# A change to a kernel

A Trainium2 kernel in raw Bass. Each change is traced through the code before it is run; then its result is given, and at the end why.

## The inputs

From the reference program:

~~~python
kernel_name = 'mk_xattn_seq_d1_seqx_r4_64a91f'
~~~

The reference program's inputs, by name, type and shape:

~~~text
x: float32 [16, 112, 320]
ctx_2048: float32 [16, 375, 512]
fside_S_0: float32 [112]
L0_xattn_W_q: float32 [320, 320]
L0_xattn_W_k: float32 [512, 320]
L0_xattn_W_v: float32 [512, 320]
L0_xattn_W_k_ip: float32 [512, 320]
L0_xattn_W_v_ip: float32 [512, 320]
L0_xattn_W_out: float32 [320, 320]
L0_xattn_b_out: float32 [320]
~~~

## The kernel

This version passes the check below. Parts that the changes do not touch are left out, as marked.

~~~python
import concourse.bass as bass
from concourse import mybir
from concourse.alu_op_type import AluOpType as ALU
from contextlib import ExitStack
F32 = mybir.dt.float32
F16 = mybir.dt.float16
ACT = mybir.ActivationFunctionType
AX = mybir.AxisListType
B, S, C = 16, 112, 320
T, E = 375, 512
NIP = 4
TX = T - NIP
H = 20
DH = C // H
P = 128
EC = E // P
CC = (C + P - 1) // P
CR = C - (CC - 1) * P
TC = T // 3
NT = 3
TROWS = [min(TC, TX - i * TC) for i in range(NT)]
NG = C // 32
HH = H // 2
VW = DH + 1 + NIP
OW = HH * 2 * VW
HALF_W = OW + HH * NIP
# ... lines 27 to 31 left out
NM = 10
PIECE_Q, PIECES_K, PIECES_V, PIECES_G = 0, (1, 2, 3), (4, 5, 9), (6, 7, 8)
PIECE_TURN_G = PIECES_G[-1]
TURNED_G = 160
# ... lines 36 to 44 stand in the diff
SOFT_AT = {(2, 0): 0, (2, 1): 1, (2, 2): 2, (3, 0): 3,
           (8, 0): 4, (8, 1): 5, (8, 2): 6, (9, 0): 7, (9, 1): 8, (9, 2): 9,
           (11, 0): 10, (11, 1): 11, (11, 2): 12, (12, 0): 13}
# ... lines 48 to 55 left out
T_PAD = NT * P
def channels(j):
    return P if j < CC - 1 else CR
class Batch:
    def __init__(self, n, odd, pair):
        self.n, self.odd, self.pair = n, odd, pair
    def next(self):
# ... lines 63 to 69 stand in the diff
        def sb(name, shape, dt=F32):
            return stack.enter_context(nc.sbuf_tensor(name, shape, dt))
        def ps(name, shape):
            return stack.enter_context(nc.psum_tensor(name, shape, F32))
        def sem(name):
            return stack.enter_context(nc.semaphore(name))
        ident = sb("ident", [P, P])
# ... lines 77 to 81 left out
        bias_sb = sb("bias_sb", [S, C])
        wq_sb = sb("wq_sb", [P, CC, CC * P])
        wo_sb = sb("wo_sb", [P, CC, C])
        wq_hi = sb("wq_hi", [P, CC, CC * P], F16)
        wq_lo = sb("wq_lo", [P, CC, CC * P], F16)
        wo_hi = sb("wo_hi", [P, CC, C], F16)
        wo_lo = sb("wo_lo", [P, CC, C], F16)
        w_raw = sb("w_raw", [P, EC, 4, C])
        w_hi = sb("w_hi", [P, EC, 2, C], F16)
        w_lo = sb("w_lo", [P, EC, 2, C], F16)
        wk_last = sb("wk_last", [P, EC, 2, CR], F16)
        ip_rows = sb("ip_rows", [B * NIP, E])
        ip_sq = sb("ip_sq", [B * NIP, E])
        ip_norm = sb("ip_norm", [B * NIP, 4])
        minus_half = sb("minus_half", [P, H])
        ip_diag = sb("ip_diag", [B * NIP, B * NIP])
        ip_inv = sb("ip_inv", [S, NIP, B])
        ip_T = sb("ip_T", [P, EC, B * NIP])
        kip_hi = sb("kip_hi", [P, CC, NIP, B], F16)
# ... lines 101 to 108 stand in the diff
        x_hi = sb("x_hi", [P, CC, S], F16)
        x_lo = sb("x_lo", [P, CC, S], F16)
        k_hi = sb("k_hi", [P, CC, T], F16)
        k_lo = sb("k_lo", [P, CC, T], F16)
        q_hi = sb("q_hi", [P, CC, 2, S_PAD], F16)
        q_lo = sb("q_lo", [P, CC, 2, S_PAD], F16)
        k_st = [sb(f"k_st{i}", [P, NG, T], F16) for i in range(2)]
        q_st = [sb(f"q_st{i}", [P, NG, 2, S_PAD], F16) for i in range(2)]
        gram_hi = [sb(f"gram_hi{i}", [TC, NT, TX], F16) for i in range(2)]
        gram_lo = [sb(f"gram_lo{i}", [TC, NT, TX], F16) for i in range(2)]
        gram_2hi = sb("gram_2hi", [TC, 2, TX], F16)
        val = [sb(f"val{i}", [TC, NT, H, 2 * VW], F16) for i in range(2)]
        low = sb("low", [S, 4])
        prob = sb("prob", [S, 4, T])
        pT_hi = sb("pT_hi", [TC, 2, NT, S_PAD], F16)
        pT_lo = sb("pT_lo", [TC, 2, NT, S_PAD], F16)
        prob_16 = sb("prob_16", [S, 2, TX], F16)
        dual = sb("dual", [S, 2, TX])
        quad_junk = sb("quad_junk", [S, 2, TX])
# ... lines 128 to 132 left out
        fused = sb("fused", [S, H, NIP])
        fmax = sb("fmax", [S, 3, H])
        fexp = sb("fexp", [S, H, NIP])
        fprob = sb("fprob", [S, H, NIP])
        fprob_T = sb("fprob_T", [H * NIP, S])
        text_out = sb("text_out", [S, C])
# ... lines 139 to 141 left out
        out_sb = sb("out_sb", [S, C])
        ps_score = [ps(f"ps_score{i}", [P, 512]) for i in range(2)]
        ps_pT = ps("ps_pT", [P, 512])
        ps_gram = [ps(f"ps_gram{i}", [P, 512]) for i in range(2)]
        ps_val = ps("ps_val", [P, 512])
        ps_prep = ps("ps_prep", [P, 512])
        ps_light = ps("ps_light", [P, 512])
        s_w = [sem(f"s_w{i}") for i in range(4)]
# ... lines 150 to 156 stand in the diff
        s_store = sem("s_store")
        s_zero, s_const, s_qmask, s_wsplit_hi, s_wsplit_lo = (sem(n) for n in ("s_zero", "s_const", "s_qmask", "s_wsplit_hi", "s_wsplit_lo"))
        s_wk_last = sem("s_wk_last")
# ... lines 160 to 166 stand in the diff
        s_prob_16, s_dual = sem("s_prob_16"), sem("s_dual")
        s_gram, s_val, s_quad, s_half = sem("s_gram"), sem("s_val"), sem("s_quad"), sem("s_half")
        s_ahead = sem("s_ahead")
        s_vals, s_chain, s_soft, s_rn = sem("s_vals"), sem("s_chain"), sem("s_soft"), sem("s_rn")
# ... lines 171 to 177 stand in the diff
                eng.wait_ge(s, value)
        def all_batches(eng, body, tail):
            pairs = B // 2
            body(Batch(0, 0, 0), True, True, False)
            body(Batch(1, 1, 0), True, True, True)
            with eng.Fori(1, pairs - 1) as i:
                body(Batch(2 * i, 0, i), True, True, True)
                body(Batch(2 * i + 1, 1, i), True, True, True)
            body(Batch(B - 2, 0, pairs - 1), True, False, True)
            body(Batch(B - 1, 1, pairs - 1), False, False, True)
            tail(Batch(B, 0, pairs))
        def load_rows(eng, dst, src, s):
            eng.dma_start(dst[:, 0:CC - 1, 0:C], src[0:(CC - 1) * P, :].rearrange("(c p) n -> p c n", p=P)).then_inc(s, 16)
            eng.dma_start(dst[0:CR, CC - 1, 0:C], src[(CC - 1) * P:C, :]).then_inc(s, 16)
        def load_context_weight(eng, i):
            eng.dma_start(w_raw[:, :, i, :], (w_k, w_v, w_k_ip, w_v_ip)[i].rearrange("(c p) n -> p c n", p=P)).then_inc(s_w[i], 16)
# ... lines 194 to 197 left out
            return restack(q_st[odd], (q_hi, q_hi, q_lo, q_lo), terms)
        def k_restack(odd, terms):
            return restack(k_st[odd], (k_hi, k_lo, k_hi, k_lo), terms)
# ... lines 201 to 212 stand in the diff
                for dst, src in q_restack(a.odd, q_terms):
                    sp.dma_start(dst, src).then_inc(s_qst[a.odd], 16)
                sp.wait_ge(s_prep_lo, NM * a.n + PIECES_K[-1] + 1)
                sp.wait_ge(s_kip, a.n + 1)
# ... lines 217 to 223 stand in the diff
                vip_view = scratch.rearrange("(n b) c -> n b c", n=NIP)
# ... lines 225 to 236 stand in the diff
            load_ctx(Batch(1, 1, 0))
            load_context_weight(sp, 3)
            sp.dma_start(bias_sb[:, :], b_out.partition_broadcast(S)).then_inc(s_small, 16)
            sp.dma_start(mask_sb[:, :], mask.rearrange("(s a) -> s a", a=1)).then_inc(s_small, 16)
            sp.wait_ge(s_const, 3)
            stack_kq(Batch(0, 0, 0), (0, 1), (0, 1, 2))
            load_rows(sp, wo_sb, w_out, s_wo)
            def body(b, prepare, turning, finishing):
                if turning:
                    load_ctx(b.next().next())
                    load_x(b.next().next())
                if isinstance(b.n, int) and b.n == 0:
                    spread_v_ip()
                if prepare:
                    stack_kq(b.next())
# ... lines 252 to 259 stand in the diff
            last.then_inc(s_zero, 1)
            nc.gpsimd.memset(ident[:, :], 0.0)
            nc.gpsimd.memset(head_rows[:, :, :], 1.0).then_inc(s_fill, 1)
            pool.wait_ge(s_fill, 1)
            nc.gpsimd.affine_select(out=ident[:, :], in_=ident[:, :], compare_op=ALU.not_equal, fill=1.0,
# ... lines 265 to 270 left out
            for t_ in (*text_hi, *text_lo):
                nc.gpsimd.memset(t_[:, :, T:T_PAD], 0.0)
# ... lines 273 to 282 left out
            nc.gpsimd.memset(attn[:, C:CC * P], 0.0)
            nc.gpsimd.memset(prob[:, :, TX:T], 0.0)
            for v in val:
                nc.gpsimd.memset(v[:, :, :, DH:DH + 1], 1.0)
                nc.gpsimd.memset(v[:, :, :, VW + DH:VW + DH + 1], 0.0)
            nc.gpsimd.memset(vip_diag[:, :, :], 0.0).then_inc(s_pool_set, 1)
# ... lines 289 to 301 stand in the diff
            nc.gpsimd.tensor_tensor(ip_norm[:, 2:3], ip_norm[:, 1:2], minus_half[0:B * NIP, 0:1], ALU.pow).then_inc(s_pool_set, 1)
            pool.wait_ge(s_small, 32)
            residual(Batch(0, 0, 0))
            def duals(b, h):
                g = H * b.n + h
                pool.wait_ge(s_prob_16, g + 1)
                reached(pool, s_quad, g - 1)
                nc.gpsimd.tensor_tensor(dual[:, h % 2, :], prob[:, h % 4, 0:TX], prob_16[:, h % 2, :], ALU.subtract).then_inc(s_dual, 1)
            def sum_values(f, half):
                pool.wait_ge(s_half, 2 * f.n + half + 1)
                o = half_sb[f.odd][:, half, 0:OW].rearrange("s (h w) -> s h w", w=2 * VW)
                return nc.gpsimd.tensor_tensor(vals[:, half * HH:(half + 1) * HH, :], o[:, :, 0:VW], o[:, :, VW:2 * VW], ALU.add)
# ... lines 314 to 317 left out
            def end(f, step, ahead=False):
                if step == VALS_STEP:
                    reached(pool, s_text_out, f.n)
                    reached(pool, s_soft, SOFT * (f.n - 1) + SOFT_ARGS)
# ... lines 322 to 327 left out
                if step == TEXT_OUT_STEP:
                    pool.wait_ge(s_vals, f.n + 1)
                    reached(pool, s_fin_ev, NF * f.n)
                    nc.gpsimd.tensor_tensor(text_out[:, :].rearrange("s (h d) -> s h d", d=DH), vals[:, :, 0:DH],
                                            rsum[:, :].unsqueeze(2).to_broadcast([S, H, DH]), ALU.mult).then_inc(s_text_out, 1)
            duals(Batch(0, 0, 0), 0)
            def body(b, prepare, turning, finishing):
                for h in range(H):
                    if h + 1 < H:
                        duals(b, h + 1)
                    elif prepare:
# ... lines 339 to 344 stand in the diff
                        sum_values(b, 0).then_inc(s_ahead, 1)
                    if not prepare and h in AHEAD_POW_STEPS:
                        pool.wait_ge(s_ahead, 1 + SOFT_NORMS)
                        inverse_roots(AHEAD_POW_STEPS.index(h))
                    if prepare and h == K_IP_STEP:
                        batch_k_ip(b.next())
                    if prepare and h == RESIDUAL_STEP:
                        residual(b.next())
# ... lines 353 to 357 left out
        def _(pe):
            def split3(dst, parts_l, parts_r, chunks):
                n, total = 0, 3 * chunks
                for c in range(chunks):
                    for a, b_ in ((0, 0), (0, 1), (1, 0)):
                        last = nc.tensor.matmul(dst, parts_l(a, c), parts_r(b_, c), start=(n == 0), stop=(n == total - 1))
# ... lines 364 to 397 stand in the diff
                    j = k - PIECES_K[0]
                    m = channels(j)
                    if j < CC - 1:
                        last = split3(bank[:, 0:TX], lambda h_, e: w[h_][:, e, 0, j * P:(j + 1) * P],
                                      lambda h_, e: text[h_][:, e, 0:TX], EC)
                    else:
                        if isinstance(a.n, int) and a.n == 0:
                            pe.wait_ge(s_wk_last, 2)
                        for e in range(EC):
                            nc.tensor.matmul(bank[:, 0:TX], wk_last[:, e, :, :].rearrange("p a c -> p (a c)"), text[0][:, e, 0:TX],
                                             start=(e == 0), stop=(e == EC - 1), skip_group_check=True)
                            last = nc.tensor.matmul(bank[0:m, 0:TX], wk_last[:, e, 0, :], text[1][:, e, 0:TX],
                                                    start=False, stop=(e == EC - 1), skip_group_check=True)
                elif k == PIECE_Q:
                    for j in range(CC):
                        last = split3(bank[:, j * S:(j + 1) * S], lambda h_, c: (wq_hi, wq_lo)[h_][0:channels(c), c, j * P:(j + 1) * P],
                                      lambda h_, c: (x_hi, x_lo)[h_][0:channels(c), c, :], CC)
                elif k in PIECES_G:
                    i = k - PIECES_G[0]
                    m, n0 = TROWS[i], i * TC
                    hi, lo = text
                    if k == PIECE_TURN_G:
                        g, blocks = gram_hi[a.odd], bank[:, TURNED_G:G_DIAG].bitcast(F16)
                        for n, (r0, c0) in enumerate(((0, 1), (0, 2), (1, 2))):
                            nc.tensor.transpose(blocks[0:TROWS[c0], n * P:n * P + TC], g[:, r0, c0 * TC:c0 * TC + TROWS[c0]], ident_16[0:TC, 0:TC])
                    for e in range(EC):
                        nc.tensor.matmul(bank[:, G_DIAG:G_DIAG + m], hi[:, e, n0:n0 + P], lo[:, e, n0:n0 + m],
                                         start=(e == 0), stop=(e == EC - 1))
# ... lines 426 to 434 left out
                last.then_inc(s_prep, 1)
            def scores(b, h):
                g = H * b.n + h
                if h == 0:
                    pe.wait_ge(s_kst[b.odd], 256 * (b.pair + 1))
                    pe.wait_ge(s_qst[b.odd], 256 * (b.pair + 1))
# ... lines 441 to 451 left out
            def products(b, h):
                g = H * b.n + h
                if h == 0:
                    pe.wait_ge(s_prep_lo, NM * (b.n + 1))
# ... lines 456 to 460 left out
                def gram_part(i):
                    hi = pT_hi[0:TROWS[i], h % 2, i, :]
# ... lines 463 to 467 left out
                def val_part(i):
# ... lines 469 to 471 left out
                    nc.tensor.matmul(ps_val[:, o:o + VW], pT_lo[0:r, h % 2, i, :], v[0:r, i, h, 0:VW], start=False,
                                     stop=(i == NT - 1), skip_group_check=True)
                if hh == 0:
                    for i in range(NT):
                        gram_part(i)
                    reached(pe, s_half, 2 * b.n + h // HH)
                    for i in range(NT):
                        val_part(i)
                else:
                    for i in range(NT):
                        gram_part(i)
                        val_part(i)
                nc.tensor.matmul(ps_val[:, OW + hh * NIP:OW + (hh + 1) * NIP], q_st[b.odd][:, h // 2, h % 2, :],
                                 k_st[b.odd][:, h // 2, TX:T], start=True, stop=True, skip_group_check=True).then_inc(s_val, 1)
            def finish(f, k):
                if k == 0:
                    pe.wait_ge(s_soft, SOFT * (f.n + 1))
                    last = nc.tensor.transpose(ps_light[0:H * NIP, 0:S], fprob[:, :, :].rearrange("s h n -> s (h n)"), ident[0:S, 0:S])
                elif k == 1:
                    pe.wait_ge(s_vip_in, 16 * H)
                    last = nc.tensor.matmul(ps_light[0:S, 0:C], fprob_T[:, :], vip_diag[:, f.n, :] if isinstance(f.n, int)
                                            else vip_diag[:, bass.ds(f.n, 1), :].rearrange("p a c -> p (a c)"), start=True, stop=True)
                elif k == 2:
                    for c in range(CC):
                        last = nc.tensor.transpose(ps_light[:, c * S:(c + 1) * S], attn[:, c * P:(c + 1) * P], ident[0:S, 0:S])
                else:
                    pe.wait_ge(s_wsplit_lo, 4)
# ... lines 499 to 528 stand in the diff
                make(start, k, SETUP_BANKS)
            pe.wait_ge(s_w[3], 16)
            for e in range(EC):
                last = nc.tensor.matmul(ps_val[0:64, 0:C], ip_T[:, e, :], w_raw[:, e, 3, :], start=(e == 0), stop=(e == EC - 1))
            last.then_inc(s_setup_pe, 1)
# ... lines 534 to 540 stand in the diff
            make(start, NM - 1, SETUP_BANKS)
# ... lines 542 to 550 stand in the diff
                    elif prepare:
                        scores(b.next(), h + 3 - H)
                    if h + 1 < H:
                        transposes(b, h + 1)
                    elif prepare:
                        transposes(b.next(), 0)
# ... lines 557 to 587 stand in the diff
                if k in PIECES_K:
                    j = k - PIECES_K[0]
                    if j == 0:
                        reached(act, s_kst[1 - a.odd], 256 * (a.last().pair + 1))
                    m = channels(j)
                    last = nc.scalar.activation(k_hi[0:m, j, 0:TX], bank[0:m, 0:TX], ACT.Copy, scale=1.0 / W_UP)
                elif k == PIECE_Q:
                    reached(act, s_qst[1 - a.odd], 256 * (a.last().pair + 1))
                    for e in range(2):
                        last = nc.scalar.activation(q_hi[:, :, e, 0:S], bank[:, 0:CC * S].rearrange("p (c s) -> p c s", s=S),
                                                    ACT.Copy, scale=q_mask[:, e:e + 1])
                elif k in PIECES_G:
                    i = k - PIECES_G[0]
                    m, n0 = TROWS[i], i * TC
                    if k == PIECE_TURN_G:
                        nc.scalar.activation(gram_hi[a.odd][:, 1, 0:TC], bank[0:TC, TURNED_G:G_DIAG].bitcast(F16)[:, 0:TC], ACT.Copy)
                    nc.scalar.activation(gram_hi[a.odd][0:m, i, n0:TX], bank[0:m, 0:TX - n0], ACT.Copy, scale=G_DOWN)
                    if i < NT - 1:
                        nc.scalar.activation(gram_2hi[0:m, i, n0 + m:TX], bank[0:m, m:TX - n0], ACT.Copy, scale=2 * G_DOWN)
                    last = nc.scalar.activation(val[a.odd][0:m, i, :, DH + 1:VW],
                                                bank[0:m, TX - n0:T - n0].unsqueeze(1).to_broadcast([m, H, NIP]), ACT.Copy, scale=G_DOWN)
                else:
                    i = PIECES_V.index(k)
                    m = TROWS[i]
                    if i == 0:
                        reached(act, s_val, H * (a.n - 1))
                    last = nc.scalar.activation(val[a.odd][0:m, i, :, 0:DH], bank[0:m, 0:C].rearrange("p (h d) -> p h d", d=DH),
                                                ACT.Copy, scale=1.0 / W_UP)
# ... lines 616 to 622 left out
            def probs_hi(b, h):
                g = H * b.n + h
                act.wait_ge(s_pT, g + 1)
                reached(act, s_val, g - 1)
                nc.scalar.activation(pT_hi[:, h % 2, :, 0:S], ps_pT[0:TC, 0:NT * S].rearrange("p (c s) -> p c s", s=S), ACT.Copy).then_inc(s_pT_hi, 1)
            def halve(b, h):
                g = H * b.n + h
                act.wait_ge(s_prob, g + 1)
                reached(act, s_dual, g - 1)
                nc.scalar.activation(prob_16[:, h % 2, :], prob[:, h % 4, 0:TX], ACT.Copy, scale=0.5).then_inc(s_prob_16, 1)
            def half_out(b, half):
                act.wait_ge(s_val, H * b.n + (half + 1) * HH)
                if half == 0:
                    reached(act, s_text_out, b.n - 1)
                    reached(act, s_soft, SOFT * (b.n - 2) + SOFT_ARGS)
                nc.scalar.activation(half_sb[b.odd][:, half, :], ps_val[0:S, 0:HALF_W], ACT.Copy).then_inc(s_half, 1)
            def fin_exp(f):
                act.wait_ge(s_soft, SOFT * f.n + SOFT_ARGS)
                reached(act, s_soft, SOFT * f.n)
                nc.scalar.activation(fexp[:, :, :], fused[:, :, :], ACT.Exp).then_inc(s_fin_exp, 1)
            def attn_out(f):
                act.wait_ge(s_fin, NF * f.n + 3)
                nc.scalar.activation(attn_hi[:, :, :].rearrange("p c s -> p (c s)"), ps_light[:, 0:CC * S], ACT.Copy).then_inc(s_attn_hi, 1)
            def store(f):
                act.wait_ge(s_fin_ev, NF * (f.n + 1))
                act.dma_start(out[f.n, :, :], out_sb[:, :]).then_inc(s_store, 16)
            act.wait_ge(s_zero, 1)
            load_rows(act, wq_sb, w_q, s_wq)
            load_context_weight(act, 0)
            start = Batch(0, 0, 0)
            def split_weight(hi, raw, s, loads):
# ... lines 654 to 660 stand in the diff
            act.wait_ge(s_qmask, 1)
            for k in (PIECE_Q, *PIECES_K):
# ... lines 663 to 669 stand in the diff
            exps(start, 1)
            make_hi(start, NM - 1, SETUP_BANKS)
# ... lines 672 to 675 left out
            def body(b, prepare, turning, finishing):
                for h in range(H):
                    if h + 1 < H:
                        probs_hi(b, h + 1)
                    elif prepare:
# ... lines 681 to 688 stand in the diff
                        exps(b, h + 3)
                    elif prepare:
                        exps(b.next(), h + 3 - H)
# ... lines 692 to 695 left out
                    elif prepare:
                        halve(b.next(), 0)
                    if finishing and h == EXP_STEP + (0 if prepare else SOFT_LATER):
                        fin_exp(b.last())
                    if finishing and h == H - 1:
                        store(b.last())
            def tail(b):
# ... lines 703 to 705 left out
                act.wait_ge(s_store, 16 * B)
            all_batches(act, body, tail)
        @block.vector
        def _(dve):
            def low_part(out_, psum, scale, hi):
# ... lines 711 to 727 stand in the diff
                if k in PIECES_K:
                    j = k - PIECES_K[0]
                    m = channels(j)
                    if j == 0:
                        reached(dve, s_kst[1 - a.odd], 256 * (a.last().pair + 1))
                    last = low_part(k_lo[0:m, j, 0:TX], bank[0:m, 0:TX], 1.0 / W_UP, k_hi[0:m, j, 0:TX])
                    if k == PIECES_K[-1]:
                        last.then_inc(s_part_lo, 1)
                        dve.wait_ge(s_part_lo, NL * a.n + 1)
                        last = add_part(k_lo[0:m, j, 0:TX], bank[m:2 * m, 0:TX], 1.0 / W_UP)
                elif k == PIECE_Q:
                    reached(dve, s_qst[1 - a.odd], 256 * (a.last().pair + 1))
                    for e in range(2):
                        last = low_part(q_lo[:, :, e, 0:S], bank[:, 0:CC * S].rearrange("p (c s) -> p c s", s=S),
                                        q_mask[:, e:e + 1], q_hi[:, :, e, 0:S])
                elif k in PIECES_G:
                    i = k - PIECES_G[0]
                    m, n0 = TROWS[i], i * TC
                    g, gl, v = gram_hi[a.odd], gram_lo[a.odd], val[a.odd]
                    low_part(gl[0:m, i, n0:n0 + m], bank[0:m, 0:m], G_DOWN, g[0:m, i, n0:n0 + m]).then_inc(s_part_lo, 1)
                    if i < NT - 1:
                        low_part(gl[0:m, i, n0 + m:TX], bank[0:m, m:TX - n0], 2 * G_DOWN, gram_2hi[0:m, i, n0 + m:TX])
                    low_part(v[0:m, i, :, VW + DH + 1:2 * VW],
                             bank[0:m, TX - n0:T - n0].unsqueeze(1).to_broadcast([m, H, NIP]), G_DOWN, v[0:m, i, :, DH + 1:VW])
                    if k == PIECE_TURN_G:
                        nc.vector.tensor_copy(g[0:m, 2, 0:2 * TC].rearrange("p (i t) -> p i t", t=TC),
                                              bank[0:m, TURNED_G:G_DIAG].bitcast(F16)[:, P:3 * P].rearrange("p (i t) -> p i t", t=P)[:, :, 0:TC])
# ... lines 755 to 764 left out
            def minimum(b, h):
# ... lines 766 to 768 left out
                nc.vector.tensor_reduce(low[:, h % 4:h % 4 + 1], ps_score[h % 2][0:S, 0:TX], AX.X, ALU.min).then_inc(s_low, 1)
            def probs_lo(b, h):
                g = H * b.n + h
                dve.wait_ge(s_pT_hi, g + 1)
                nc.vector.tensor_tensor(pT_lo[:, h % 2, :, 0:S], ps_pT[0:TC, 0:NT * S].rearrange("p (c s) -> p c s", s=S),
                                        pT_hi[:, h % 2, :, 0:S], ALU.subtract).then_inc(s_pT_lo, 1)
# ... lines 775 to 796 left out
            def soft(f, k, ahead=False):
                def over_ip(v):
                    return v.unsqueeze(2).to_broadcast([S, H, NIP])
                v, reduce, pair = nc.vector, nc.vector.tensor_reduce, nc.vector.tensor_tensor
# ... lines 801 to 828 left out
                elif k == 11:
                    last = v.reciprocal(fmax[:, 2, :], fmax[:, 1, :])
                elif k == 12:
                    last = v.tensor_scalar(fmax[:, 1, :], fmax[:, 2, :], mask_sb[:, 0:1], None, ALU.mult)
                else:
                    reached(dve, s_fin, NF * f.n)
                    last = pair(fprob[:, :, :], fexp[:, :, :], over_ip(fmax[:, 1, :]), ALU.mult)
                last.then_inc(s_soft, 1)
            def finish(f, k):
                dve.wait_ge(s_fin, NF * f.n + k + 1)
                if k == 0:
                    last = nc.vector.tensor_copy(fprob_T[:, :], ps_light[0:H * NIP, 0:S])
                elif k == 1:
                    dve.wait_ge(s_text_out, f.n + 1)
                    last = nc.vector.tensor_tensor(attn[:, 0:C], ps_light[0:S, 0:C], text_out[:, :], ALU.add)
                elif k == 2:
                    dve.wait_ge(s_attn_hi, f.n + 1)
                    hi, lo = (t[:, :, :].rearrange("p c s -> p (c s)") for t in (attn_hi, attn_lo))
                    last = nc.vector.tensor_tensor(lo, ps_light[:, 0:CC * S], hi, ALU.subtract)
                else:
                    reached(dve, s_store, 16 * f.n)
                    last = nc.vector.scalar_tensor_tensor(out=out_sb[:, :], in0=ps_light[0:S, 0:C], scalar=1.0 / W_UP, in1=x_bias[f.odd][:, :],
                                                          op0=ALU.mult, op1=ALU.add)
                last.then_inc(s_fin_ev, 1)
            start = Batch(0, 0, 0)
            dve.wait_ge(s_const, 2)
            nc.vector.tensor_reduce(q_mask[:, :], head_rows[:, :, :], AX.X, ALU.add).then_inc(s_chain, 1)
# ... lines 856 to 862 stand in the diff
            split_weight(0, wq_lo[:, :, :], wq_sb[:, :, :], wq_hi[:, :, :])
            split_weight(1, w_lo[:, :, 0, :], w_raw[:, :, 0, :], w_hi[:, :, 0, :])
            low_part(wk_last[:, :, 1, :], w_raw[:, :, 0, C - CR:C], W_UP, w_hi[:, :, 0, C - CR:C]).then_inc(s_wk_last, 1)
            make_lo(start, PIECE_Q, SETUP_BANKS)
            dve.wait_ge(s_prep_lo, PIECE_Q + 1)
# ... lines 868 to 882 stand in the diff
            last.then_inc(s_setup_ev, 1)
            split_weight(2, w_lo[:, :, 1, :], w_raw[:, :, 1, :], w_hi[:, :, 1, :])
            dve.wait_ge(s_prep_lo, PIECES_K[-1] + 1)
# ... lines 886 to 892 stand in the diff
            nc.vector.tensor_scalar(ip_norm[:, 1:2], ip_norm[:, 0:1], EPS * EPS, None, ALU.max).then_inc(s_ipsq, 1)
            for k in PIECES_V[:2]:
                make_lo(start, k, SETUP_BANKS)
            dve.wait_ge(s_pool_set, 2)
            nc.vector.tensor_scalar(ip_norm[:, 3:4], ip_norm[:, 2:3], SEM_SCALE / G_DOWN, None, ALU.mult).then_inc(s_chain, 1)
# ... lines 898 to 909 stand in the diff
            make_lo(start, NM - 1, SETUP_BANKS)
            probs_lo(start, 0)
# ... lines 912 to 914 left out
            def body(b, prepare, turning, finishing):
                later = 0 if prepare else SOFT_LATER
                def softly(h, place):
                    if finishing and (h - later, place) in SOFT_AT:
                        soft(b.last(), SOFT_AT[h - later, place])
                for h in range(H):
                    if h + 3 < H:
                        minimum(b, h + 3)
                    elif prepare:
                        minimum(b.next(), h + 3 - H)
                    softly(h, 0)
                    if h + 1 < H:
                        probs_lo(b, h + 1)
                    elif prepare:
# ... lines 929 to 936 stand in the diff
                    quadratic(b, h)
                    softly(h, 2)
                    if not prepare and h in AHEAD_NORM_STEPS:
                        norms_ahead(b, AHEAD_NORM_STEPS.index(h))
            def tail(b):
                for k in range(SOFT):
                    soft(b.last(), k, ahead=True)
# ... lines 944 to 950 stand in the diff
    import concourse.bacc as bacc
# ... lines 952 to 959 stand in the diff
    build(nc, *args)
    r = run_bass_kernel_spmd(nc, [arrays], core_ids=[0])
    return r.results[0]["out_0"]
~~~

## The check

Each version is built for the chip and then run in the instruction-level simulator with its race detector on. The run must end, and the outputs must be finite and agree with the reference within bounds. A version can fail by a data race, a semaphore race, a deadlock, NaN or inf, wrong values, a read of memory that it has not written, or a refusal by the build. The simulator fills memory that was never written with NaN and refuses most reads of bytes that still belong to an earlier tile.

## Change 1, to the kernel above

~~~diff
--- before.py
+++ after.py
@@ -36,9 +36,9 @@
 G_DIAG = 384
 NL = 4
 MAKE_STEP = {2 * k: k for k in range(NM)}
-NX = 4
-PIECES_TEXT, PIECE_X = (0, 1, 2), 3
-TURN_STEP = {1: 0, 3: 1, 5: 2, 11: 3}
+NX = EC + 1
+PIECES_TEXT, PIECE_X = tuple(range(EC)), EC
+SPLIT_STEP = {1: 0, 3: 1, 5: 2, 7: 3, 11: 4}
 NF = 4
 FINISH_STEP = {13: 0, 15: 1, 17: 2, 18: 3}
 VALS_STEP, POW_STEPS, EXP_STEP = 0, (3, 4, 5, 6), 10
@@ -63,7 +63,7 @@
         return Batch(self.n + 1, 1 - self.odd, self.pair + self.odd)
     def last(self):
         return Batch(self.n - 1, 1 - self.odd, self.pair - (1 - self.odd))
-def build(nc, x, ctx, mask, w_q, w_k, w_v, w_k_ip, w_v_ip, w_out, b_out, out):
+def build(nc, x, x_t, ctx_t, ip, ip_t, mask, w_q, w_k, w_v, w_k_ip, w_v_ip, w_out, b_out, out):
     scratch = nc.dram_tensor("v_ip_scratch", (B * NIP, C), F32, kind="Internal").ap()
     stack = ExitStack()
     with stack:
@@ -101,8 +101,9 @@
         kip_lo = sb("kip_lo", [P, CC, NIP, B], F16)
         vip_rows = sb("vip_rows", [B * NIP, C])
         vip_diag = sb("vip_diag", [H * NIP, B, C])
-        ctx_sb = sb("ctx_sb", [TC, NT, E])
-        x_sb = [sb(f"x_sb{i}", [S, CC * P]) for i in range(2)]
+        ctx_sb = sb("ctx_sb", [P, EC, T])
+        x_sb = [sb(f"x_sb{i}", [S, C]) for i in range(2)]
+        xt_sb = [sb(f"xt_sb{i}", [P, CC, S]) for i in range(2)]
         x_bias = [sb(f"x_bias{i}", [S, C]) for i in range(2)]
         text_hi = [sb(f"text_hi{i}", [P, EC, T_PAD], F16) for i in range(2)]
         text_lo = [sb(f"text_lo{i}", [P, EC, T_PAD], F16) for i in range(2)]
@@ -150,7 +151,8 @@
         s_wq, s_wo, s_ip = sem("s_wq"), sem("s_wo"), sem("s_ip")
         s_small = sem("s_small")
         s_ctx, s_x = sem("s_ctx"), [sem(f"s_x{i}") for i in range(2)]
-        s_ctx0 = [sem(f"s_ctx0_{i}") for i in range(NT)]
+        s_xt = [sem(f"s_xt{i}") for i in range(2)]
+        s_ctx0 = [sem(f"s_ctx0_{e}") for e in range(EC)]
         s_vip_out, s_vip_in = sem("s_vip_out"), sem("s_vip_in")
         s_kst = [sem(f"s_kst{i}") for i in range(2)]
         s_qst = [sem(f"s_qst{i}") for i in range(2)]
@@ -160,7 +162,7 @@
         s_pool_set, s_fill, s_ipsq, s_ipdiag = sem("s_pool_set"), sem("s_fill"), sem("s_ipsq"), sem("s_ipdiag")
         s_setup_pe, s_setup_ev = sem("s_setup_pe"), sem("s_setup_ev")
         s_prep, s_prep_hi, s_prep_lo, s_part_lo = sem("s_prep"), sem("s_prep_hi"), sem("s_prep_lo"), sem("s_part_lo")
-        s_turn, s_turn_hi, s_turn_lo = sem("s_turn"), sem("s_turn_hi"), sem("s_turn_lo")
+        s_split_hi, s_split_lo = sem("s_split_hi"), sem("s_split_lo")
         s_xbias, s_kip = sem("s_xbias"), sem("s_kip")
         s_score, s_low, s_prob = sem("s_score"), sem("s_low"), sem("s_prob")
         s_pT, s_pT_hi, s_pT_lo = sem("s_pT"), sem("s_pT_hi"), sem("s_pT_lo")
@@ -171,7 +173,6 @@
         s_fin_exp, s_attn_hi = sem("s_fin_exp"), sem("s_attn_hi")
         s_text_out, s_fin, s_fin_ev = sem("s_text_out"), sem("s_fin"), sem("s_fin_ev")
         SETUP_BANKS = (ps_prep, ps_gram[0], ps_gram[1])
-        TURN_BANKS = (*ps_score, ps_pT, ps_light)
         block = stack.enter_context(nc.Block())
         def reached(eng, s, value):
             if not (isinstance(value, int) and value <= 0):
@@ -201,12 +202,16 @@
         @block.sync
         def _(sp):
             def load_ctx(a):
-                sp.wait_ge(s_turn, NX * (a.n - 1) + PIECES_TEXT[-1] + 1)
-                sp.dma_start(ctx_sb[:, :, :], ctx[a.n, :, :].rearrange("(c p) e -> p c e", p=TC)).then_inc(s_ctx, 16)
+                sp.wait_ge(s_split_hi, NX * (a.n - 1) + PIECES_TEXT[-1] + 1)
+                sp.wait_ge(s_split_lo, NX * (a.n - 1) + PIECES_TEXT[-1] + 1)
+                sp.dma_start(ctx_sb[:, :, :], ctx_t[a.n, :, :].rearrange("(c p) t -> p c t", p=P)).then_inc(s_ctx, 16)
             def load_x(a):
-                reached(sp, s_turn, NX * (a.n - 2) + PIECE_X + 1)
+                reached(sp, s_split_hi, NX * (a.n - 1))
+                reached(sp, s_split_lo, NX * (a.n - 1))
+                sp.dma_start(xt_sb[a.odd][:, 0:CC - 1, :], x_t[a.n, 0:(CC - 1) * P, :].rearrange("(c p) s -> p c s", p=P)).then_inc(s_xt[a.odd], 16)
+                sp.dma_start(xt_sb[a.odd][0:CR, CC - 1, :], x_t[a.n, (CC - 1) * P:C, :]).then_inc(s_xt[a.odd], 16)
                 reached(sp, s_xbias, a.n - 1)
-                sp.dma_start(x_sb[a.odd][:, 0:C], x[a.n, :, :]).then_inc(s_x[a.odd], 16)
+                sp.dma_start(x_sb[a.odd][:, :], x[a.n, :, :]).then_inc(s_x[a.odd], 16)
             def stack_kq(a, q_terms=range(4), k_terms=range(4)):
                 reached(sp, s_score, H * (a.n - 1))
                 sp.wait_ge(s_prep_lo, NM * a.n + PIECE_Q + 1)
@@ -217,7 +222,7 @@
                 for dst, src in k_restack(a.odd, k_terms):
                     sp.dma_start(dst, src).then_inc(s_kst[a.odd], 16)
             def spread_v_ip():
-                sp.wait_ge(s_setup_ev, 4)
+                sp.wait_ge(s_setup_ev, 3)
                 sp.dma_start(scratch[:, :], vip_rows[:, :]).then_inc(s_vip_out, 16)
                 sp.wait_ge(s_vip_out, 16)
                 sp.wait_ge(s_pool_set, 1)
@@ -225,12 +230,12 @@
                 for h in range(H):
                     sp.dma_start(vip_diag[h * NIP:(h + 1) * NIP, :, h * DH:(h + 1) * DH],
                                  vip_view[:, :, h * DH:(h + 1) * DH]).then_inc(s_vip_in, 16)
-            for c in range(NT):
-                sp.dma_start(ctx_sb[:, c, :], ctx[0, c * TC:(c + 1) * TC, :]).then_inc(s_ctx0[c], 16)
+            for e in range(EC):
+                sp.dma_start(ctx_sb[:, e, :], ctx_t[0, e * P:(e + 1) * P, :]).then_inc(s_ctx0[e], 16)
             sp.wait_ge(s_zero, 1)
             load_x(Batch(0, 0, 0))
-            for n in range(NIP):
-                sp.dma_start(ip_rows[n * B:(n + 1) * B, :], ctx[:, TX + n, :]).then_inc(s_ip, 16)
+            sp.dma_start(ip_rows[:, :], ip[:, :]).then_inc(s_ip, 16)
+            sp.dma_start(ip_T[:, :, :], ip_t.rearrange("(c p) n -> p c n", p=P)).then_inc(s_ip, 16)
             load_context_weight(sp, 2)
             load_context_weight(sp, 1)
             load_x(Batch(1, 1, 0))
@@ -252,8 +257,8 @@
             all_batches(sp, body, lambda b: None)
         @block.gpsimd
         def _(pool):
-            for x_ in x_sb:
-                nc.gpsimd.memset(x_[:, C:CC * P], 0.0)
+            for x_ in xt_sb:
+                nc.gpsimd.memset(x_[:, CC - 1, :], 0.0)
             nc.gpsimd.memset(wq_sb[:, 0:CC - 1, C:CC * P], 0.0)
             for w_ in (wq_sb, wo_sb):
                 last = nc.gpsimd.memset(w_[:, CC - 1, :], 0.0)
@@ -289,13 +294,21 @@
             def residual(a):
                 pool.wait_ge(s_x[a.odd], 16 * (a.pair + 1))
                 reached(pool, s_fin_ev, NF * (a.n - 1))
-                nc.gpsimd.tensor_tensor(x_bias[a.odd][:, :], x_sb[a.odd][:, 0:C], bias_sb[:, :], ALU.add).then_inc(s_xbias, 1)
+                nc.gpsimd.tensor_tensor(x_bias[a.odd][:, :], x_sb[a.odd][:, :], bias_sb[:, :], ALU.add).then_inc(s_xbias, 1)
             def batch_k_ip(a):
                 reached(pool, s_kst[1 - a.odd], 256 * (a.last().pair + 1))
                 for k_, ip in ((k_hi, kip_hi), (k_lo, kip_lo)):
                     last = nc.gpsimd.tensor_copy(k_[:, :, TX:T], ip[:, :, :, bass.ds(a.n, 1)].rearrange("p c n a -> p c (n a)"))
                 last.then_inc(s_kip, 1)
-            pool.wait_ge(s_setup_ev, 3)
+            def split_lo(a, k):
+                pool.wait_ge(s_split_hi, NX * a.n + k + 1)
+                if k in PIECES_TEXT:
+                    hi, lo = (t[a.odd][:, k, 0:T] for t in (text_hi, text_lo))
+                    last = nc.gpsimd.tensor_tensor(lo, ctx_sb[:, k, :], hi, ALU.subtract)
+                else:
+                    last = nc.gpsimd.tensor_tensor(x_lo[:, :, :], xt_sb[a.odd][:, :, :], x_hi[:, :, :], ALU.subtract)
+                last.then_inc(s_split_lo, 1)
+            pool.wait_ge(s_setup_ev, 2)
             batch_k_ip(Batch(0, 0, 0))
             pool.wait_ge(s_ipsq, 1)
             pool.wait_ge(s_pool_set, 1)
@@ -339,6 +352,8 @@
                         duals(b.next(), 0)
                     if finishing:
                         end(b.last(), h)
+                    if turning and h in SPLIT_STEP:
+                        split_lo(b.next().next(), SPLIT_STEP[h])
                     if not prepare and h == AHEAD_VALS_STEP:
                         pool.wait_ge(s_text_out, b.n)
                         pool.wait_ge(s_soft, SOFT * (b.n - 1) + SOFT_ARGS)
@@ -364,34 +379,14 @@
                         n += 1
                 return last
             w = (w_hi, w_lo)
-            def light_bank_free(turned, finished):
-                reached(pe, s_turn_lo, turned)
-                reached(pe, s_turn_hi, turned)
-                reached(pe, s_fin_ev, finished)
-            def turn(a, k, banks=(ps_light,)):
-                bank = banks[k % len(banks)]
-                if k in PIECES_TEXT:
-                    i = k - PIECES_TEXT[0]
-                    if isinstance(a.n, int) and a.n == 0:
-                        pe.wait_ge(s_ctx0[i], 16)
-                    elif i == 0:
-                        pe.wait_ge(s_ctx, 16 * a.n)
-                    for e in range(EC):
-                        last = nc.tensor.transpose(bank[:, e * TC:(e + 1) * TC], ctx_sb[:, i, e * P:(e + 1) * P], ident[0:TC, 0:TC])
-                else:
-                    pe.wait_ge(s_x[a.odd], 16 * (a.pair + 1))
-                    for c in range(CC):
-                        last = nc.tensor.transpose(bank[:, c * S:(c + 1) * S], x_sb[a.odd][:, c * P:(c + 1) * P], ident[0:S, 0:S])
-                last.then_inc(s_turn, 1)
             def make(a, k, banks=(ps_prep,)):
                 bank = banks[k % len(banks)]
                 text = (text_hi[a.odd], text_lo[a.odd])
                 reached(pe, s_prep_lo, NM * a.n + k + 1 - len(banks))
                 if k == PIECE_Q:
-                    pe.wait_ge(s_turn_lo, NX * (a.n + 1))
-                    pe.wait_ge(s_turn_hi, NX * (a.n + 1))
+                    pe.wait_ge(s_split_lo, NX * (a.n + 1))
                 if k == PIECES_K[0]:
-                    pe.wait_ge(s_turn_lo, NX * a.n + PIECES_TEXT[-1] + 1)
+                    pe.wait_ge(s_split_lo, NX * a.n + PIECES_TEXT[-1] + 1)
                 if k == PIECE_TURN_G:
                     pe.wait_ge(s_prep_hi, NM * a.n + PIECES_G[1] + 1)
                 if k in PIECES_K:
@@ -499,30 +494,20 @@
                     last = split3(ps_light[0:S, 0:C], lambda h_, c: (attn_hi, attn_lo)[h_][0:channels(c), c, :],
                                   lambda h_, c: (wo_hi, wo_lo)[h_][0:channels(c), c, :], CC)
                 last.then_inc(s_fin, 1)
-            start, second = Batch(0, 0, 0), Batch(1, 1, 0)
+            start = Batch(0, 0, 0)
             pe.wait_ge(s_const, 1)
-            for k in range(NX):
-                turn(start, k, TURN_BANKS)
-            pe.wait_ge(s_ip, 16 * NIP)
-            for e in range(EC):
-                last = nc.tensor.transpose(ps_val[:, e * 64:(e + 1) * 64], ip_rows[:, e * P:(e + 1) * P], ident[0:64, 0:64])
-            last.then_inc(s_setup_pe, 1)
             pe.wait_ge(s_wsplit_lo, 1)
             make(start, PIECE_Q, SETUP_BANKS)
             pe.wait_ge(s_wsplit_lo, 2)
             for k in PIECES_K:
                 make(start, k, SETUP_BANKS)
-            pe.wait_ge(s_setup_ev, 1)
+            pe.wait_ge(s_ip, 32)
             pe.wait_ge(s_w[2], 16)
-            light_bank_free(NX, 0)
             for j in range(CC):
                 for e in range(EC):
                     last = nc.tensor.matmul(ps_light[0:channels(j), j * 64:(j + 1) * 64], w_raw[:, e, 2, j * P:j * P + channels(j)],
                                             ip_T[:, e, :], start=(e == 0), stop=(e == EC - 1))
             last.then_inc(s_setup_pe, 1)
-            pe.wait_ge(s_setup_ev, 3)
-            for k in range(NX):
-                turn(second, k, TURN_BANKS)
             pe.wait_ge(s_const, 3)
             pe.wait_ge(s_wsplit_lo, 3)
             for k in range(PIECES_V[0], PIECES_G[1]):
@@ -534,7 +519,7 @@
             for k in PIECES_G[1:]:
                 make(start, k, SETUP_BANKS)
             pe.wait_ge(s_ipdiag, 1)
-            light_bank_free(2 * NX, 0)
+            pe.wait_ge(s_setup_ev, 2)
             nc.tensor.matmul(ps_light[0:S, 0:64], ones[:, :], ip_diag[:, :], start=True, stop=True).then_inc(s_setup_pe, 1)
             scores(start, 0)
             scores(start, 1)
@@ -542,9 +527,9 @@
             transposes(start, 0)
             scores(start, 2)
             pe.wait_ge(s_prep_lo, NM)
-            pe.wait_ge(s_setup_ev, 5)
+            pe.wait_ge(s_setup_ev, 4)
             def body(b, prepare, turning, finishing):
-                turned, finished = (NX * (b.n + 2) if turning else NX * B), (NF * (b.n - 1) if finishing else 0)
+                finished = NF * (b.n - 1) if finishing else 0
                 for h in range(H):
                     if h + 3 < H:
                         scores(b, h + 3)
@@ -557,31 +542,31 @@
                     products(b, h)
                     if prepare and h in MAKE_STEP:
                         make(b.next(), MAKE_STEP[h])
-                    if turning and h in TURN_STEP:
-                        light_bank_free(turned, finished)
-                        turn(b.next().next(), TURN_STEP[h])
-                        turned = turned + 1
                     if finishing and h in FINISH_STEP:
-                        light_bank_free(turned, finished)
+                        reached(pe, s_fin_ev, finished)
                         finish(b.last(), FINISH_STEP[h])
                         finished = finished + 1
             def tail(b):
                 for k in range(NF):
-                    light_bank_free(NX * B, NF * (B - 1) + k)
+                    pe.wait_ge(s_fin_ev, NF * (B - 1) + k)
                     finish(b.last(), k)
             all_batches(pe, body, tail)
         @block.scalar
         def _(act):
-            def turn_hi(a, k, banks=(ps_light,)):
-                bank = banks[k % len(banks)]
-                act.wait_ge(s_turn, NX * a.n + k + 1)
+            def split_hi(a, k, first=False):
                 if k in PIECES_TEXT:
-                    i = k - PIECES_TEXT[0]
-                    last = nc.scalar.activation(text_hi[a.odd][:, :, i * TC:(i + 1) * TC],
-                                                bank[:, 0:EC * TC].rearrange("p (e t) -> p e t", t=TC), ACT.Copy)
+                    if first:
+                        act.wait_ge(s_ctx0[k], 16)
+                    elif k == 0:
+                        act.wait_ge(s_ctx, 16 * a.n)
+                    if k == 0:
+                        reached(act, s_prep, NM * (a.n - 1))
+                    last = nc.scalar.activation(text_hi[a.odd][:, k, 0:T], ctx_sb[:, k, :], ACT.Copy)
                 else:
-                    last = nc.scalar.activation(x_hi[:, :, :].rearrange("p c s -> p (c s)"), bank[:, 0:CC * S], ACT.Copy)
-                last.then_inc(s_turn_hi, 1)
+                    act.wait_ge(s_xt[a.odd], 32 * (a.pair + 1))
+                    reached(act, s_prep, NM * (a.n - 1) + PIECE_Q + 1)
+                    last = nc.scalar.activation(x_hi[:, :, :], xt_sb[a.odd][:, :, :], ACT.Copy)
+                last.then_inc(s_split_hi, 1)
             def make_hi(a, k, banks=(ps_prep,)):
                 bank = banks[k % len(banks)]
                 act.wait_ge(s_prep, NM * a.n + k + 1)
@@ -654,7 +639,7 @@
                 act.wait_ge(s, 16 * loads)
                 nc.scalar.activation(hi, raw, ACT.Copy, scale=W_UP).then_inc(s_wsplit_hi, 1)
             for k in range(NX):
-                turn_hi(start, k, TURN_BANKS)
+                split_hi(start, k, first=True)
             split_weight(wq_hi[:, :, :], wq_sb[:, :, :], s_wq, 2)
             split_weight(w_hi[:, :, 0, :], w_raw[:, :, 0, :], s_w[0], 1)
             nc.scalar.activation(wk_last[:, :, 0, :], w_raw[:, :, 0, C - CR:C], ACT.Copy, scale=W_UP).then_inc(s_wk_last, 1)
@@ -663,7 +648,7 @@
                 make_hi(start, k, SETUP_BANKS)
             split_weight(w_hi[:, :, 1, :], w_raw[:, :, 1, :], s_w[1], 1)
             for k in range(NX):
-                turn_hi(Batch(1, 1, 0), k, TURN_BANKS)
+                split_hi(Batch(1, 1, 0), k)
             for k in range(PIECES_V[0], NM - 1):
                 make_hi(start, k, SETUP_BANKS)
             exps(start, 0)
@@ -681,8 +666,8 @@
                         probs_hi(b.next(), 0)
                     if prepare and h - 1 in MAKE_STEP:
                         make_hi(b.next(), MAKE_STEP[h - 1])
-                    if turning and h - 1 in TURN_STEP:
-                        turn_hi(b.next().next(), TURN_STEP[h - 1])
+                    if turning and h in SPLIT_STEP:
+                        split_hi(b.next().next(), SPLIT_STEP[h])
                     if finishing and FINISH_STEP.get(h - 1) == 2:
                         attn_out(b.last())
                     if h + 3 < H:
@@ -711,17 +696,14 @@
                 return nc.vector.scalar_tensor_tensor(out=out_, in0=psum, scalar=scale, in1=hi, op0=ALU.mult, op1=ALU.subtract)
             def add_part(io, psum, scale):
                 return nc.vector.scalar_tensor_tensor(out=io, in0=psum, scalar=scale, in1=io, op0=ALU.mult, op1=ALU.add)
-            def turn_lo(a, k, banks=(ps_light,)):
-                bank = banks[k % len(banks)]
-                dve.wait_ge(s_turn_hi, NX * a.n + k + 1)
+            def split_lo(a, k):
+                dve.wait_ge(s_split_hi, NX * a.n + k + 1)
                 if k in PIECES_TEXT:
-                    i = k - PIECES_TEXT[0]
-                    hi, lo = (t[a.odd][:, :, i * TC:(i + 1) * TC] for t in (text_hi, text_lo))
-                    last = nc.vector.tensor_tensor(lo, bank[:, 0:EC * TC].rearrange("p (e t) -> p e t", t=TC), hi, ALU.subtract)
+                    hi, lo = (t[a.odd][:, k, 0:T] for t in (text_hi, text_lo))
+                    last = nc.vector.tensor_tensor(lo, ctx_sb[:, k, :], hi, ALU.subtract)
                 else:
-                    hi, lo = (t[:, :, :].rearrange("p c s -> p (c s)") for t in (x_hi, x_lo))
-                    last = nc.vector.tensor_tensor(lo, bank[:, 0:CC * S], hi, ALU.subtract)
-                last.then_inc(s_turn_lo, 1)
+                    last = nc.vector.tensor_tensor(x_lo[:, :, :], xt_sb[a.odd][:, :, :], x_hi[:, :, :], ALU.subtract)
+                last.then_inc(s_split_lo, 1)
             def make_lo(a, k, banks=(ps_prep,)):
                 bank = banks[k % len(banks)]
                 dve.wait_ge(s_prep_hi, NM * a.n + k + 1)
@@ -856,7 +838,7 @@
             dve.wait_ge(s_chain, 1)
             nc.vector.tensor_scalar(q_mask[:, :], q_mask[:, :], -Q_SCALE / W_UP, None, ALU.mult).then_inc(s_qmask, 1)
             for k in range(NX):
-                turn_lo(start, k, TURN_BANKS)
+                split_lo(start, k)
             def split_weight(n, lo, raw, hi):
                 dve.wait_ge(s_wsplit_hi, n + 1)
                 low_part(lo, raw, W_UP, hi).then_inc(s_wsplit_lo, 1)
@@ -868,15 +850,13 @@
             dve.wait_ge(s_const, 3)
             for dst, src in q_restack(0, (2, 3)):
                 nc.vector.tensor_copy(dst, src).then_inc(s_qst[0], 16)
-            dve.wait_ge(s_setup_pe, 1)
-            nc.vector.tensor_copy(ip_T[:, :, :].rearrange("p e t -> p (e t)"), ps_val[:, 0:EC * 64]).then_inc(s_setup_ev, 1)
             for k in PIECES_K:
                 make_lo(start, k, SETUP_BANKS)
-            dve.wait_ge(s_setup_pe, 2)
+            dve.wait_ge(s_setup_pe, 1)
             for m, c0, c1 in ((P, 0, CC - 1), (CR, CC - 1, CC)):
                 last = nc.vector.tensor_copy(kip_hi[0:m, c0:c1, :, :].rearrange("p c n b -> p (c n b)"), ps_light[0:m, c0 * 64:c1 * 64])
             last.then_inc(s_setup_ev, 1)
-            dve.wait_ge(s_setup_ev, 2)
+            dve.wait_ge(s_setup_ev, 1)
             for m, c0, c1 in ((P, 0, CC - 1), (CR, CC - 1, CC)):
                 last = nc.vector.tensor_tensor(kip_lo[0:m, c0:c1, :, :].rearrange("p c n b -> p (c n b)"), ps_light[0:m, c0 * 64:c1 * 64],
                                                kip_hi[0:m, c0:c1, :, :].rearrange("p c n b -> p (c n b)"), ALU.subtract)
@@ -886,7 +866,7 @@
             dve.wait_ge(s_kip, 1)
             for dst, src in k_restack(0, (3,)):
                 nc.vector.tensor_copy(dst, src).then_inc(s_kst[0], 16)
-            dve.wait_ge(s_ip, 16 * NIP)
+            dve.wait_ge(s_ip, 32)
             nc.vector.tensor_tensor_reduce(out=ip_sq[:, :], in0=ip_rows[:, :], in1=ip_rows[:, :], scale=1.0, scalar=0.0,
                                            op0=ALU.mult, op1=ALU.add, accum_out=ip_norm[:, 0:1]).then_inc(s_chain, 1)
             dve.wait_ge(s_chain, 2)
@@ -898,12 +878,12 @@
             dve.wait_ge(s_chain, 3)
             nc.vector.tensor_scalar(ip_diag[:, :], ident[0:64, 0:64], ip_norm[:, 3:4], None, ALU.mult).then_inc(s_ipdiag, 1)
             for k in range(NX):
-                turn_lo(Batch(1, 1, 0), k, TURN_BANKS)
+                split_lo(Batch(1, 1, 0), k)
             for k in PIECES_G:
                 make_lo(start, k, SETUP_BANKS)
+            dve.wait_ge(s_setup_pe, 2)
+            nc.vector.tensor_copy(vip_rows[:, :], ps_val[0:64, 0:C]).then_inc(s_setup_ev, 1)
             dve.wait_ge(s_setup_pe, 3)
-            nc.vector.tensor_copy(vip_rows[:, :], ps_val[0:64, 0:C]).then_inc(s_setup_ev, 1)
-            dve.wait_ge(s_setup_pe, 4)
             nc.vector.tensor_copy(ip_inv[:, :, :].rearrange("s n b -> s (n b)"), ps_light[0:S, 0:64]).then_inc(s_setup_ev, 1)
             minimum(start, 0)
             minimum(start, 1)
@@ -929,8 +909,6 @@
                         probs_lo(b.next(), 0)
                     if prepare and h - 1 in MAKE_STEP:
                         make_lo(b.next(), MAKE_STEP[h - 1])
-                    if turning and h - 1 in TURN_STEP:
-                        turn_lo(b.next().next(), TURN_STEP[h - 1])
                     if finishing and h - 1 in FINISH_STEP:
                         finish(b.last(), FINISH_STEP[h - 1])
                     softly(h, 1)
@@ -944,7 +922,7 @@
                 for k in range(NF):
                     finish(b.last(), k)
             all_batches(dve, body, tail)
-_INS = ['x', 'ctx_2048', 'fside_S_0', 'L0_xattn_W_q', 'L0_xattn_W_k', 'L0_xattn_W_v', 'L0_xattn_W_k_ip', 'L0_xattn_W_v_ip',
+_INS = ['fside_S_0', 'L0_xattn_W_q', 'L0_xattn_W_k', 'L0_xattn_W_v', 'L0_xattn_W_k_ip', 'L0_xattn_W_v_ip',
         'L0_xattn_W_out', 'L0_xattn_b_out']
 def kernel(**inputs):
     import numpy as np
@@ -952,8 +930,12 @@
     from concourse.bass_utils import run_bass_kernel_spmd
     nc = bacc.Bacc("TRN2", target_bir_lowering=False, num_devices=1)
     arrays, args = {}, []
-    for name in _INS:
-        a = np.ascontiguousarray(inputs[name])
+    x, ctx = np.asarray(inputs["x"]), np.asarray(inputs["ctx_2048"])
+    ip = ctx[:, TX:, :].transpose(1, 0, 2).reshape(B * NIP, E)
+    laid = {"x": x, "x_t": x.transpose(0, 2, 1), "ctx_t": ctx.transpose(0, 2, 1), "ip": ip, "ip_t": ip.T}
+    laid.update({name: inputs[name] for name in _INS})
+    for name, value in laid.items():
+        a = np.ascontiguousarray(value)
         arrays[f"in_{name}"] = a
         args.append(nc.dram_tensor(f"in_{name}", a.shape, mybir.dt.from_np(a.dtype), kind="ExternalInput").ap())
     args.append(nc.dram_tensor("out_0", (B, S, C), F32, kind="ExternalOutput").ap())
~~~

### Trace

1. Hunks in order.
- Constants: NX = 5, PIECES_TEXT = (0..3), PIECE_X = 4; TURN_STEP becomes SPLIT_STEP {1:0, 3:1, 5:2, 7:3, 11:4}.
- `build` takes x, x_t, ctx_t, ip, ip_t.
- ctx_sb becomes [128,4,375], x_sb [112,320], new xt_sb pair [128,3,112].
- Semaphores: s_xt pair, four s_ctx0, s_split_hi/lo for s_turn*; TURN_BANKS gone.
- SP: load_ctx, load_x, spread_v_ip count 3, ip_rows and ip_T by DMA.
- Pool: memset of xt_sb, residual slice, new split_lo for batches 2 and up.
- PE: turn, light_bank_free and the ip transposes removed; setup counts lowered by one.
- ACT: split_hi reads SBUF. DVE: split_lo for batches 0 and 1 only; setup counts.
- Host: the laid-out arrays.

2. Host layout. Argument order is x, x_t, ctx_t, ip, ip_t, then mask, w_q, ..., b_out, out, which matches the signature. `ctx[:, TX:, :].transpose(1, 0, 2)` gives row n*16+b, the order of the old `ip_rows[n * B:(n + 1) * B]`. x_t[n] is (320,112), so `0:256` folds to [128,2,112] and `256:320` fills 64 rows. ctx_t[n] is (512,375), folding to [128,4,375]. ip_t (512,64) folds to [128,4,64], equal to the old transpose. In `batch_k_ip` the loop name `ip` is local to that function. Shapes agree.

3. Are rows 64..127 of xt_sb[:,2,:] written before `split_hi` reads all 128? Pool memsets the whole chunk in both buffers ahead of the memset that carries s_zero; each core takes Pool instructions in order, so completion of the last covers them. SP runs `sp.wait_ge(s_zero, 1)` before load_x(0). Later loads touch only rows 0..63, so the zeros stay. Two DMAs give 32 per use; ACT waits `32 * (a.pair + 1)`, the full count, as the Trainium skill on DMA demands for landed data.

4. Reuse of xt_sb and ctx_sb. load_x(2) waits both split semaphores at 5: all of batch 0. load_x(7) waits 30: batches 0..5. load_ctx(1) waits 4, load_ctx(2) waits 9, load_ctx(15) waits 74: the four text pieces of the batch before, on both reading engines. x_sb waits s_xbias at a.n-1, the residual of batch a-2. Each is sufficient.

5. Reuse of text_hi/lo and x_hi/lo. split_hi(a,0) waits s_prep at 10*(a-1), so all PE pieces of a-2 are finished; a=2 gives 10, a=15 gives 140. The x piece waits 10*(a-1)+1, Q of a-1. Does that also order the writer of the low halves? Pool follows `pool.wait_ge(s_split_hi, NX * a.n + k + 1)`, so it inherits both. Pool's earlier read of x_hi precedes Q, because make(a, Q) waits s_split_lo at 5*(a+1). Both hazards are covered.

6. s_split_lo has two incrementers: DVE for counts 1..10, Pool from 11. Can Pool's first come before DVE's tenth? Pool's needs s_split_hi >= 11, hence ACT's split_hi(2,0), which needs s_prep >= 10. PE's make(start, 9) with three banks waits s_prep_lo >= 7. DVE's make_lo order is 0,1,2,3,4,5, then split_lo(1,0..4), then 6,7,8, then 9. Count seven is piece 6, behind all five batch-1 splits on a strict FIFO engine. The s_prep_lo increment itself stands in left-out lines; one per piece is what the waits imply. So DVE's ten increments precede Pool's. The waits at 4, 5, 9 and 10 each have one meaning. s_split_hi has ACT only.

7. Setup counts. s_setup_pe is now kip 1, vip 2, inverse 3; DVE waits 1, 2, 3. s_setup_ev is kip_hi 1, kip_lo 2, vip_rows 3, ip_inv 4. DVE waits 1 before kip_lo; Pool waits 2 before batch_k_ip, SP 3 before the scratch store, PE 4 before the body. PE reads ip_T after `pe.wait_ge(s_ip, 32)`, both DMAs. No count was left at its old value.

8. ps_light and ps_val without light_bank_free. The kip matmul is the first use of ps_light. The inverse matmul waits s_setup_ev 2, after both kip reads. Body finishes come after s_setup_ev 4. In the body PE uses the bank only in `finish`: batch 1 starts at 0 (skipped), then 1, 2, 3; a middle body starts at 4*(b-1). Step k waits 4f+k, and evacuation of k=2 on DVE itself waits for ACT's s_attn_hi. ps_val holds vip from its first use, read before count 3, ahead of products. No bank is shared by two engines unordered.

9. Deadlock at setup. ACT does split_hi(0), weights, Q and K highs, then split_hi(1), before the V highs. split_hi(1,0) needs load_ctx(1), which needs DVE's first four splits; these sit early on DVE, behind Pool's s_const 2, and otherwise need only ACT. split_hi(1,4) needs s_xt[1], loaded with no wait of its own behind s_zero, and s_prep 1. DVE's make_lo(4) waits on ACT's V highs, which wait for nothing from DVE's split_lo(1). The chain advances.

10. Deadlock in the body. At h=1 of body b ACT waits s_ctx for b+2. SP reaches that load after stack_kq(b), whose needs were issued in body b-1. Pool issues duals(h+1), end, then split_lo at h; ACT's split_hi(h) stands before halve(h+1) and waits on no Pool work of step h. quadratic(h) uses dual(h), issued at the head of Pool's step h-1. At h=11 the x piece needs Q of b+1, made at h=0. Turning stops after b=13, so batch 15 is the last split. No cycle shows.

11. Operands and space. Pool's subtraction uses SBUF only, F32 minus F16 into F16; no PSUM operand, and mixed widths already appear in duals. Growth is 2688 - 512 - 144 = 2032 bytes per partition. The visible buffers sum to about 190 KiB against about 208 KiB usable; left-out allocations keep this from being exact.

12. Weighing. No fault was met on the printed lines. The riskiest new access is Pool taking over the low split and s_split_lo from DVE; `reached(act, s_prep, NM * (a.n - 1))` closes it through PE's bank wait. Residual doubt lies in the left-out lines and the space total. The forecast is a pass.

Verdict before the run: it passes the check (chance of passing: 85 in 100).

### Result

The version passed the check. It also gave the right result on a Trainium2 chip.

## Why change 1 passed

A near version failed with a data race:

~~~text
RaceCondition: Serialization hazard (Pool instruction with Q7 core 0 writing SBUF partitions 64-79 then Pool instruction with Q7 core 4 writing SBUF partitions 64-79): the earlier instruction is Pool instruction #6 and engine Pool is only synchronized with Pool instructions through #4 when the current instruction issues; two Q7 cores both reading, or both writing, the same 16 SBUF partitions at the same time can corrupt data and hang the Pool engine (seen on trn2 hardware). Make the Pool engine wait for the earlier instruction's completion before it issues the current one.
Earlier instruction:
I-404 :  PL Memset out=[dt.float32@xt_sb1_set+21728:[[336, 64], [1, 112]]] mode=Const constant=0 
[cut]
~~~

From that version to this one:

~~~diff
--- before.py
+++ after.py
@@ -259,5 +259,5 @@
         def _(pool):
             for x_ in xt_sb:
-                nc.gpsimd.memset(x_[CR:P, CC - 1, :], 0.0)
+                nc.gpsimd.memset(x_[:, CC - 1, :], 0.0)
             nc.gpsimd.memset(wq_sb[:, 0:CC - 1, C:CC * P], 0.0)
             for w_ in (wq_sb, wo_sb):
~~~

The place that could most easily have broken is the zero fill of the padding rows of `xt_sb`. The layout needs the fill only in rows 64..127 of the last chunk, since the loads fill rows 0..63. The passing line is `nc.gpsimd.memset(x_[:, CC - 1, :], 0.0)`. It starts at partition 0, as does the next Pool instruction, `nc.gpsimd.memset(wq_sb[:, 0:CC - 1, C:CC * P], 0.0)`, so the same core serves the same 16 partitions in both.

The near version wrote `x_[CR:P, CC - 1, :]`, starting at partition 64. The deciding rule comes from the message: cores are counted from the operand's start, so core 0 served 64-79 there, and core 4 serves them in an instruction starting at 0, with no wait between. The earlier instruction named is the `xt_sb1` memset. The later one is cut, likely the `wq_sb` memset. The tensors differ, so the partitions collide and the bytes do not. The GPSIMD page warns that consecutive Pool instructions are no barrier between cores. The message gives this hazard as real on trn2; the near version on the chip is not run.

The loads in `load_x` that overwrite the zeroed rows 0..63 are issued after `sp.wait_ge(s_zero, 1)`, which stands before the first call of `load_x`.

The trace in hindsight. Step 3 decided the key access: it covers the zeros, the order against the loads and "each core takes Pool instructions in order". Against the collision in the message that order protects only while a partition keeps its core; the start partition, on which this rests, was not examined.

Step 11 is false: "The visible buffers sum to about 190 KiB". Recounted with `S_PAD` taken as 128 (not printed), they come to 180,124 bytes, about 176 KiB. The growth of 2032 bytes is right.

Step 6 rests on a left-out `s_prep_lo` increment, and step 10 on the left-out `quadratic`. The result settles the space doubt and shows no deadlock.

To carry over. When a change adds or narrows a Pool instruction, compare its operands' start partitions with those of neighbouring Pool instructions that have no wait between them: a different start puts another Q7 core on the same 16 partitions, even for different tensors.
